# A change to a kernel

A Trainium2 kernel in raw Bass. Each change is traced through the code before it is run; then its result is given, and at the end why.

## The inputs

From the reference program:

~~~python
kernel_name = 'mk_xattn_ffn_d1_seqx_r4_f8a158'
~~~

The reference program's inputs, by name, type and shape:

~~~text
x: float32 [16, 112, 512]
ctx_2048: float32 [16, 375, 512]
mask_BxS2_bk0: bool [16, 375]
L0_ffn_gate_weight: float32 [64, 512]
L0_ffn_gate_up_proj: float32 [64, 384, 512]
L0_ffn_down_proj: float32 [64, 512, 192]
L0_ffn_similarity: float32 [64, 64]
~~~

## The kernel

This version passes the check below. Parts that the changes do not touch are left out, as marked.

~~~python
from contextlib import ExitStack
import concourse.bass as bass
from concourse import mybir
ALU = mybir.AluOpType
ACT = mybir.ActivationFunctionType
AX = mybir.AxisListType.X
F32 = mybir.dt.float32
F32R = mybir.dt.float32r
BF16 = mybir.dt.bfloat16
I32 = mybir.dt.int32
U32 = mybir.dt.uint32
U8 = mybir.dt.uint8
P = 128
B, T, D = 16, 112, 512
M, MK = 375, 3
MC = 128
MP = MK * MC
DK = D // P
E, TOPK, SELK = 64, 8, 4
THRESH = 0.5
F = 192
FR = F - P
TOK = B * T
LIST_PARTS = (2048, 16)
LIST = sum(LIST_PARTS)
FILLED = 1920
LINE = 16
NEAR = 640
PADS = 128
OVER = 128
PAD_LIST = E * LIST
ROWS = TOK + PADS
ROW = D + E
ENTERS = T * TOPK // P
NSENT = TOPK - SELK
MAX_OVER = 128
OVER_STEPS = TOK // OVER
SIZES = [(2, 3, 128), (8, 3, 112), (7, 3, 96), (17, 2, 128), (16, 2, 112), (12, 2, 96), (1, 2, 80)]
RANKED = [(nt, m) for n, nt, m in SIZES for _ in range(n)]
STATIC = len(RANKED)
CAP_STEPS = []
_first = 0
for _i, (_n, _nt, _m) in enumerate(SIZES):
    _first += _n
    _next = SIZES[_i + 1][1] * SIZES[_i + 1][2] if _i + 1 < len(SIZES) else 0
    CAP_STEPS.append((_first, _nt * _m - _next))
TILES_BEFORE = [sum(nt for nt, m in RANKED[:u]) for u in range(STATIC + 1)]
SUM_TILES = [sum(nt for nt, m in RANKED[i::2]) for i in range(2)]
WIDE = max(nt * m for nt, m in RANKED)
RAW1, LISTS, WTS, XGS = 3, 8, 4, 3
W1_PARTS = 3
W1_PART = DK * 2 * F // W1_PARTS
XS, CTXS, MASKS, STORED = 6, 3, 4, 3
assert STATIC == E - 1
EPS = 1e-5
SCALE = float(D) ** -0.5
NEG = 1e30
LOW_KEY = -87.33
class At:
    def __init__(self, n):
        self.n = n
        self.par, self.turn = n % 2, n // 2
        self.four, self.turn4 = n % 4, n // 4
    def on(self, ring):
        return self.n % ring
    def nth(self, ring):
        return self.n // ring
    def __sub__(self, lag):
        return At(self.n - lag)
class Unit:
    def __init__(self, n, g=None):
        self.loop = g is not None
        self.slot = n
        self.nt, self.m = RANKED[n] if n < STATIC else (1, OVER)
        self.rows = self.nt * self.m
        self.n = n if g is None else g + n
        self.t0 = TILES_BEFORE[n] if g is None else g + TILES_BEFORE[n]
        self.tile = TILES_BEFORE[n]
    def on(self, ring):
        return self.slot % ring
    def turn(self, ring):
        return self.n // ring if not self.loop else self.n - self.slot + self.slot // ring
    def turn_of_tile(self, ring, t):
        earlier = sum(1 for v in range(self.slot) if v % ring == self.slot % ring and RANKED[v][0] > t)
        return earlier if not self.loop else self.n - self.slot + earlier
    def sums(self):
        return self.slot % 2
    def landed(self, back):
        upto = max(self.slot - back + 1, 0)
        tiles = sum(nt for v, (nt, m) in enumerate(RANKED[:upto]) if v % 2 == (self.slot - back) % 2)
        return tiles * 16
    def landed_before(self):
        tiles = sum(nt for v, (nt, m) in enumerate(RANKED[:self.slot]) if v % 2 == self.slot % 2)
        return tiles * 16 if not self.loop else (self.n - self.slot + tiles) * 16
    def units_freed(self, ring):
        return self.n if self.loop else max(self.n - ring + 1, 0)
    def tiles_freed(self, ring):
        return self.t0 if self.loop else TILES_BEFORE[max(self.n - ring + 1, 0)]
def program(nc, x, ctx, ctxT, mask, gwT, w1, w2a, w2b, sim, out):
    table = nc.dram_tensor("list_table", (PAD_LIST + PADS, LINE), I32, kind="Internal").ap()
    second = nc.dram_tensor("second_sum", (ROWS, D), F32, kind="Internal").ap()
    normed = nc.dram_tensor("normed_tokens", (ROWS, ROW), F32, kind="Internal").ap()
    with ExitStack() as stack:
        def sb(name, shape, dt=F32):
            return stack.enter_context(nc.sbuf_tensor(name, shape, dt))
        def two(name, shape, dt=F32):
            return [sb(f"{name}{i}", shape, dt) for i in range(2)]
        early = ExitStack()
        def sb1(name, shape, dt=F32):
            return early.enter_context(nc.sbuf_tensor(name, shape, dt))
        def two1(name, shape, dt=F32):
            return [sb1(f"{name}{i}", shape, dt) for i in range(2)]
        def rstd_tiles(name):
            return {k: early.enter_context(nc.sbuf_tensor(f"rstd_{name}_{k}", [T, 1], F32)) for k in ("var", "log", "rough", "square", "half", "exact")}
        def sem(name):
            return stack.enter_context(nc.semaphore(name))
        def sems(name, n):
            return [sem(f"{name}{i}") for i in range(n)]
        def sem2(name):
            return [sem(f"{name}{i}") for i in range(2)]
        bank = [stack.enter_context(nc.psum_tensor(f"bank{i}", [P, 512], F32)) for i in range(8)]
        ident = sb("ident", [P, P])
        not_ident = sb("not_ident", [E, E])
        tri = sb("tri", [T, T], BF16)
        minus = sb("minus", [T, T], BF16)
        tri_incl = sb("tri_incl", [E, E], BF16)
        ones_b = sb("ones_b", [P, P], BF16)
        ones_f = sb("ones_f", [E, 1])
        col_i = sb("col_i", [P, MAX_OVER], I32)
        col = sb("col", [P, MAX_OVER])
        part_of = sb("part_of", [2, 1]); from_last = sb("from_last", [2, E]); list_base = sb("list_base", [2, E], BF16)
        spread_to = sb("spread_to", [T, P])
        turn_of = sb("turn_of", [T, P - T, ENTERS])
        column_is = sb("column_is", [T, ENTERS])
        cap_is = sb("cap_is", [E, len(SIZES)])
        cap = sb("cap", [E, 1])
        over_thr = sb("over_thr", [E, OVER_STEPS])
        over_row = sb("over_row", [1, MAX_OVER])
        row_i = sb("row_i", [P, 1], I32)
        row = sb("row", [P, 1])
        zeros = sb("zeros", [P, ROW])
        blank = sb("blank", [E, PADS, LINE], I32)
        sim_s = sb("sim_s", [E, E])
        gw_s = sb("gw_s", [P, DK, E])
        x1 = [sb(f"x1_{i}", [T, D]) for i in range(STORED)]
        xn2 = [sb(f"xn2_{i}", [T, D]) for i in range(STORED)]
        wd = [sb(f"wd{i}", [T, E]) for i in range(STORED)]
        slot8 = [sb(f"slot8_{i}", [P, ENTERS], I32) for i in range(4)]
        token = [sb(f"token_{i}", [P, ENTERS, LINE], I32) for i in range(4)]
        prim = sb("prim", [E, E]); pen = sb("pen", [E, E]); simd = sb("simd", [E, E])
        sime = sb("sime", [E, E]); cand = sb("cand", [E, E]); candm = sb("candm", [E, E])
        best = sb("best", [E, 8]); bidx = sb("bidx", [E, 8], U32); bidxf = sb("bidxf", [E, 1])
        cp = sb("cp", [E, 1]); tot = sb("tot", [E, 1]); sec = sb("sec", [E, 1])
        rep = sb("rep", [E, 1]); repl = sb("repl", [E, 1]); diff = sb("diff", [E, 1])
        ahead = sb("ahead", [E, E]); own_key = sb("own_key", [E, 1]); all_keys = sb("all_keys", [E, E])
        rank = sb("rank", [E, 1]); perm = sb("perm", [E, E])
        of_expert = sb("of_expert", [E, 4]); of_rank = sb("of_rank", [E, 4])
        over_is = sb("over_is", [E, OVER_STEPS]); nover = sb("nover", [E, 1]); nover_b = sb("nover_b", [E, 16], BF16)
        cum = sb("cum", [E, 1]); before_ = sb("before_", [E, 1]); begun = sb("begun", [E, MAX_OVER])
        owns = sb("owns", [E, MAX_OVER]); entry = sb("entry", [E, 1]); first = sb("first", [E, 1])
        over_at = sb("over_at", [1, MAX_OVER])
        prow = sb("prow", [1, 2 * E + 3 * MAX_OVER + 1], I32)
        raw1 = [sb(f"raw1_{i}", [P, DK * 2 * F]) for i in range(RAW1)]
        raw2 = two("raw2_", [P, 2, D])
        w1h = [sb("w1h0", [P, DK, 2 * F], F32R)]
        w1l = [sb("w1l0", [P, DK, 2 * F], F32R)]
        w2h = two("w2h", [P, 2, D], F32R)
        w2l = two("w2l", [P, D], F32R)
        lists = [sb(f"list{i}", [P, 3, LINE], I32) for i in range(LISTS)]
        over_list = sb("over_list", [P, 1], I32)
        wt = [sb(f"wt{i}", [P, 3]) for i in range(WTS)]
        xa = [sb1(f"x_in{i}", [T, D]) for i in range(XS)]
        ctxT_s = [sb1(f"ctxT_s{i}", [P, DK, MP]) for i in range(CTXS)]
        ctx_s = [sb1(f"ctx_s{i}", [MC, MK, D]) for i in range(CTXS)]
        mask_s = [sb1(f"mask_s{i}", [T, M], U8) for i in range(MASKS)]
        st_a = sb1("st_a", [T, 6]); mv_a = sb1("mv_a", [T, 2]); rstd_a = rstd_tiles("a")
        xn = two1("xn", [T, D])
        xnT = two1("xnT", [P, DK, T])
        madd = two1("madd", [T, M])
        shift_a = sb1("shift_a", [T, 1]); shift_c = sb1("shift_c", [T, 1])
        sc = two1("scores", [T, M])
        nmax = two1("nmax", [T, 1])
        pr = two1("probs", [T, MP])
        rsum = two1("rsum", [T, 1])
        pT = two1("probsT", [MC, MK, T])
        rinv = sb1("rinv", [T, 1]); rval = sb1("rval", [T, 1])
        st_c = sb1("st_c", [T, 6]); mv_c = sb1("mv_c", [T, 2]); rstd_c = rstd_tiles("c")
        xn2T = two1("xn2T", [P, DK, T])
        lmax = sb1("lmax", [T, 1])
        key = two1("key", [T, E + NSENT])
        key8 = sb1("key8", [T, TOPK])
        key4 = sb1("key4", [T, TOPK])
        rest = sb1("rest", [T, 2, E + NSENT])
        mk = two1("mk", [T, 2, E], BF16)
        run = two1("run", [T, 2, E], BF16)
# ... lines 196 to 211 left out
        ys = two("ys", [P, 3, D])
        const_pool = sem("const_pool"); const_dve = sem("const_dve"); const_in = sem("const_in")
        filled = sem("filled"); far_filled = sem("far_filled")
        x_in = sems("x_in", XS); ctxT_in = sems("ctxT_in", CTXS); ctx_in = sems("ctx_in", CTXS)
        mask_in = sems("mask_in", MASKS)
# ... lines 217 to 233 left out
        NORM, NORMED, SCORE, RESID, RENORM, TOP, PLACE, SLOTS = 1, 1, 1, 2, 1, 2, 2, 1
        def split_wait(eng, s, value):
            wait(eng, s, value)
            if not isinstance(value, int):
                eng.sem_inc(spacer, 1)
        def wait(eng, s, value):
            if not isinstance(value, int) or value > 0:
                eng.wait_ge(s, value)
        class Chain:
            count = 0
            def __init__(self, eng, s, told, n):
                self.eng, self.s, self.told, self.base, self.c = eng, s, told, n * told, 0
            def link(self, ins, tell=False, alone=False):
                if tell:
# ... lines 248 to 250 left out
                    if self.c < self.told:
                        (split_wait if alone else wait)(self.eng, self.s, self.base + self.c)
                else:
                    Chain.count += 1
# ... lines 255 to 257 left out
                    self.eng.wait_ge(linked, mine)
            def done(self):
                assert self.c == self.told, (self.c, self.told)
            @staticmethod
            def start_again(eng):
                if Chain.count:
                    eng.wait_ge(linked, Chain.count)
                    eng.sem_clear(linked)
                Chain.count = 0
        def taking_turns(slot, *stages):
            going = []
            batches(slot, *((lag, lambda b, stage=stage: going.append(stage(b))) for lag, stage in stages))
            while going:
                going = [chain for chain in going if next(chain, "ended") != "ended"]
        def phase1(eng, body):
            for n in range(-3, B + 5):
                body(At(n))
        def batches(slot, *stages):
            for lag, stage in stages:
                b = slot - lag
                if 0 <= b.n < B:
                    stage(b)
        LAST = Unit(STATIC)
        def turned(u, t):
            return bank[3 + (u.tile + t) % 2][:, 0:DK * u.m].rearrange("p (c t) -> p c t", c=DK)
        def y_bank(u, t):
            return bank[5 + (u.tile + t) % 3]
        def freed_before(u, t, ring):
            return u.t0 + t if u.loop else max(u.t0 + t - ring + 1, 0)
        def stage(do, n, *args):
            if 0 <= n < STATIC:
                do(Unit(n), *args)
        def early_stage(do, n, *args):
            if 0 <= n <= STATIC:
                do(Unit(n), *args)
        def overs_of(eng):
            eng.wait_ge(c_plan, PLAN)
            return eng.value_load(prow[0:1, NOVERS:NOVERS + 1], min_val=1, max_val=MAX_OVER - 1)
        def over_loop(eng, late, early):
            overs = overs_of(eng)
            with eng.Fori(0, overs) as g:
                late(Unit(STATIC, g))
                early(Unit(STATIC, g + 1))
            return overs
        block = stack.enter_context(nc.Block())
        @block.sync
        def _(sp):
            CLEAR_AT = [B - 1, B, B + 1]
            FILL_AT, FAR_AT = 1, range(2, 8)
            def load_x(b):
                wait(sp, c_resid, (b.n - XS) * RESID + 1)
                sp.dma_start(xa[b.on(XS)][:], x[b.n]).then_inc(x_in[b.on(XS)], 16)
            def load_mask(b):
                wait(sp, madd_s, b.n - MASKS + 1)
                sp.dma_start(mask_s[b.on(MASKS)][:], mask[b.n:b.n + 1].broadcast_to([T, M])).then_inc(mask_in[b.on(MASKS)], 16)
            def load_ctxT(b):
                wait(sp, score_ps, b.n - CTXS + 1)
                sp.dma_start(ctxT_s[b.on(CTXS)][:], ctxT[b.n]).then_inc(ctxT_in[b.on(CTXS)], 16)
            def load_ctx(b):
                wait(sp, read_ps, b.n - CTXS + 1)
                sp.dma_start(ctx_s[b.on(CTXS)][:], ctx[b.n]).then_inc(ctx_in[b.on(CTXS)], 16)
            def store(b):
                sp.wait_ge(c_resid, b.n * RESID + 1)
                sp.dma_start(out[b.n * T:(b.n + 1) * T, :], x1[b.on(STORED)][:]).then_inc(x1_out[b.on(STORED)], 16)
            def store_normed(b):
                sp.wait_ge(xn2_s, b.n + 1)
                sp.dma_start(normed[b.n * T:(b.n + 1) * T, 0:D], xn2[b.on(STORED)][:]).then_inc(xn2_out[b.on(STORED)], 16)
            def store_weights(b):
                sp.wait_ge(c_place, b.n * PLACE + 1)
                sp.dma_start(normed[b.n * T:(b.n + 1) * T, D:ROW], wd[b.on(STORED)][:]).then_inc(wd_out[b.on(STORED)], 16)
            def fill_lists(i, done):
                per_expert = table[0:PAD_LIST].rearrange("(e n) c -> e (n c)", e=E)
                sp.dma_start(per_expert[:, i * PADS * LINE:(i + 1) * PADS * LINE],
                             blank[:].rearrange("p n c -> p (n c)")).then_inc(done, 16)
            def fill(b):
                sp.wait_ge(const_pool, 2)
                for i in range(PADS // P):
                    sp.dma_start(out[TOK + i * P:TOK + (i + 1) * P, :], zeros[:, 0:D]).then_inc(filled, 16)
                    sp.dma_start(normed[TOK + i * P:TOK + (i + 1) * P, :], zeros[:]).then_inc(filled, 16)
                sp.wait_ge(const_pool, 3)
                for i in range(NEAR // PADS):
                    fill_lists(i, filled)
                sp.dma_start(table[PAD_LIST:PAD_LIST + PADS].rearrange("(o n) c -> o (n c)", o=1),
                             blank[0:1].rearrange("o n c -> o (n c)")).then_inc(filled, 16)
            def clear_sum(i):
                sp.dma_start(second[i * P:(i + 1) * P, :], zeros[:, 0:D]).then_inc(cleared_sum, 16)
            def slot(s):
                if s.n in CLEAR_AT:
                    for i in range(CLEAR_AT.index(s.n) * ROWS // P // len(CLEAR_AT), (CLEAR_AT.index(s.n) + 1) * ROWS // P // len(CLEAR_AT)):
                        clear_sum(i)
                batches(s, (-3, load_x), (-3, load_mask), (-2, load_ctxT), (-1, load_ctx))
                if s.n == -1:
                    sp.dma_start(gw_s[:], gwT).then_inc(const_in, 16)
                    sp.dma_start(sim_s[:], sim).then_inc(const_in, 16)
                if s.n == FILL_AT:
                    fill(s)
                if s.n in FAR_AT:
                    far = (FILLED - NEAR) // PADS
                    for i in range(far * FAR_AT.index(s.n) // len(FAR_AT), far * (FAR_AT.index(s.n) + 1) // len(FAR_AT)):
                        fill_lists(NEAR // PADS + i, far_filled)
                batches(s, (2, store), (3, store_normed), (5, store_weights))
            phase1(sp, slot)
            sp.wait_ge(c_plan, PLAN_STATIC)
            def weights_of(u):
                at = bass.ds(u.n - STATIC + 2 * E + MAX_OVER, 1) if u.loop else (
                    slice(E + u.n, E + u.n + 1) if u.n < STATIC else slice(2 * E + MAX_OVER, 2 * E + MAX_OVER + 1))
                return sp.value_load(prow[0:1, at], min_val=0, max_val=E - 1)
            def load_list(u):
                if u.loop:
                    split_wait(sp, kept, u.n - STATIC)
                    split_wait(sp, gathered[u.on(XGS)][0], u.turn_of_tile(XGS, 0) * 16)
                else:
                    wait(sp, scattered[u.sums()], u.landed(LISTS))
                if u.slot < STATIC:
                    at = sp.value_load(prow[0:1, u.n:u.n + 1], min_val=0, max_val=E - 1) * LIST
                else:
                    i = bass.ds(u.n - STATIC + 2 * E, 1) if u.loop else slice(2 * E, 2 * E + 1)
                    at = sp.value_load(prow[0:1, i], min_val=0, max_val=PAD_LIST)
                rows = table[bass.ds(at, u.rows), :].rearrange("(t p) c -> p t c", p=u.m)
                sp.dma_start(lists[u.on(LISTS)][0:u.m, 0:u.nt, :], rows).then_inc(list_in[u.on(LISTS)], 16)
            def load_w1(u):
                split_wait(sp, w1l_s, u.units_freed(RAW1))
                e = weights_of(u)
                for i in range(W1_PARTS):
                    part = slice(i * W1_PART, (i + 1) * W1_PART)
                    sp.dma_start(raw1[u.on(RAW1)][:, part], w1[bass.ds(e, 1), :, part].rearrange("a p f -> (a p) f")
                                 ).then_inc(w1_in[u.on(RAW1)], 16)
            def load_w2(u):
                split_wait(sp, w2l_s, u.units_freed(2))
                e = weights_of(u)
                sp.dma_start(raw2[u.on(2)][:, 0, :], w2a[bass.ds(e, 1)].rearrange("a p f -> (a p) f")).then_inc(w2_in[u.on(2)], 16)
                sp.dma_start(raw2[u.on(2)][0:FR, 1, :], w2b[bass.ds(e, 1)].rearrange("a p f -> (a p) f")).then_inc(w2_in[u.on(2)], 16)
            load_w1(Unit(0))
            load_w1(Unit(1))
            load_w2(Unit(0))
            for i in range(4):
                sp.wait_ge(tabled[i], B // 4 * ENTERS * 16)
            for n in range(4):
                load_list(Unit(n))
            load_w1(Unit(2))
            load_w2(Unit(1))
            for r in range(STATIC):
                if r + 4 == STATIC:
                    sp.wait_ge(c_plan, PLAN)
                early_stage(load_list, r + 4)
                if r > 0:
                    early_stage(load_w1, r + 2)
                early_stage(load_w2, r + 1) if r > 0 else None
            def next_over(u):
                load_list(u)
                load_w1(u)
                load_w2(u)
            overs = over_loop(sp, lambda u: None, next_over)
            sp.wait_ge(scattered[0], SUM_TILES[0] * 16)
            split_wait(sp, scattered[1], (overs + SUM_TILES[1]) * 16)
            sp.wait_ge(merged, 16)
            split_wait(sp, list_in[LAST.on(LISTS)], (overs + LAST.turn(LISTS) + 1) * 16)
            split_wait(sp, w1_in[LAST.on(RAW1)], (overs + LAST.turn(RAW1) + 1) * 16 * W1_PARTS)
            split_wait(sp, w2_in[LAST.on(2)], (overs + LAST.turn(2) + 1) * 32)
            split_wait(sp, gathered[LAST.on(XGS)][0], (overs + LAST.turn_of_tile(XGS, 0) + 1) * 16)
        @block.gpsimd
        def _(pool):
            nc.gpsimd.memset(ident[:], 0.0).then_inc(cleared, 1)
            pool.wait_ge(cleared, 1)
            nc.gpsimd.affine_select(out=ident[:], in_=ident[:], compare_op=ALU.not_equal, fill=1.0, base=0,
                                    pattern=[[-1, P]], channel_multiplier=1).then_inc(const_pool, 1)
            nc.gpsimd.memset(zeros[:], 0.0).then_inc(const_pool, 1)
            nc.gpsimd.memset(blank[:], 0).then_inc(cleared, 1)
            for i in range(4):
                nc.gpsimd.memset(token[i][:], 0).then_inc(cleared, 1)
            pool.wait_ge(cleared, 6)
            nc.gpsimd.iota(blank[:, :, 0], [[1, PADS]], base=TOK,
                           channel_multiplier=0).then_inc(const_pool, 1)
            nc.gpsimd.memset(tri[:], -1.0).then_inc(cleared, 1)
            nc.gpsimd.memset(tri_incl[:], 1.0).then_inc(cleared, 1)
            nc.gpsimd.memset(spread_to[:], 1.0).then_inc(cleared, 1)
            nc.gpsimd.memset(turn_of[:], 0.0).then_inc(cleared, 1)
            pool.wait_ge(cleared, 10)
            nc.gpsimd.affine_select(out=tri[:], in_=tri[:], compare_op=ALU.is_gt, fill=0.0, base=0,
                                    pattern=[[1, T]], channel_multiplier=-1).then_inc(const_pool, 1)
            nc.gpsimd.affine_select(out=tri_incl[:], in_=tri_incl[:], compare_op=ALU.is_ge, fill=0.0, base=0,
                                    pattern=[[1, E]], channel_multiplier=-1).then_inc(const_pool, 1)
            nc.gpsimd.memset(ones_b[:], 1.0).then_inc(const_pool, 1)
            nc.gpsimd.memset(minus[:], -1.0).then_inc(const_pool, 1)
            nc.gpsimd.memset(ones_f[:], 1.0).then_inc(const_pool, 1)
            nc.gpsimd.iota(col_i[:], [[1, MAX_OVER]], base=0, channel_multiplier=0).then_inc(const_pool, 1)
            nc.gpsimd.iota(row_i[:], [[0, 1]], base=0, channel_multiplier=1).then_inc(const_pool, 1)
            nc.gpsimd.affine_select(out=spread_to[:], in_=spread_to[:], compare_op=ALU.is_ge, fill=0.0, base=T * ENTERS,
                                    pattern=[[-ENTERS, P]], channel_multiplier=1).then_inc(cleared, 1)
            nc.gpsimd.affine_select(out=turn_of[:], in_=turn_of[:], compare_op=ALU.not_equal, fill=1.0, base=0,
                                    pattern=[[-ENTERS, P - T], [-1, ENTERS]], channel_multiplier=1).then_inc(const_pool, 1)
            for i in range(4):
                nc.gpsimd.iota(token[i][:, :, 0], [[1, ENTERS]], base=T * (i - 4) - T * ENTERS,
                               channel_multiplier=ENTERS).then_inc(cleared, 1)
            pool.wait_ge(cleared, 15)
            nc.gpsimd.affine_select(out=spread_to[:], in_=spread_to[:], compare_op=ALU.is_ge, fill=0.0,
                                    base=-T * ENTERS + ENTERS - 1, pattern=[[ENTERS, P]], channel_multiplier=-1
                                    ).then_inc(const_pool, 1)
            for i in range(4):
                nc.gpsimd.iota(token[i][0:T, :, 0], [[0, ENTERS]], base=T * (i - 4), channel_multiplier=1).then_inc(const_pool, 1)
            for p in range(2):
                for i in range(NSENT):
                    nc.gpsimd.memset(key[p][:, E + i:E + i + 1], float(i + 1)).then_inc(const_pool, 1)
            for p in range(2):
                nc.gpsimd.memset(pr[p][:, M:MP], 0.0).then_inc(const_pool, 1)
            for i in range(NSENT):
                nc.gpsimd.memset(key4[:, SELK + i:SELK + i + 1], float(i + 1)).then_inc(const_pool, 1)
            nc.gpsimd.memset(of_expert[:], 0.0).then_inc(const_pool, 1)
            nc.gpsimd.memset(run[0][:], 0.0).then_inc(const_pool, 1)
            def enter(b):
                if b.n == 0:
                    pool.wait_ge(filled, FILLS * 16)
                if b.n == NEAR // T:
                    pool.wait_ge(far_filled, (FILLED - NEAR) // PADS * 16)
                split_wait(pool, c_slots, (b.n + 1) * SLOTS)
                for k in range(ENTERS):
                    pool.indirect_dma_start(table, bass.IndirectOffsetOnAxis(ap=slot8[b.four][:, k:k + 1], axis=0),
                                            token[b.four][:, k, :], None).then_inc(tabled[b.four], 16)
            phase1(pool, lambda s: batches(s, (4, enter)))
            for i in range(STORED):
                stores = len(range(i, B, STORED))
                pool.wait_ge(xn2_out[i], stores * 16)
                pool.wait_ge(wd_out[i], stores * 16)
                pool.wait_ge(x1_out[i], stores * 16)
            pool.wait_ge(cleared_sum, ROWS // P * 16)
            pool.wait_ge(c_plan, PLAN_STATIC)
            def gather(u):
                split_wait(pool, list_in[u.on(LISTS)], (u.turn(LISTS) + 1) * 16)
                split_wait(pool, xT_ps, u.tiles_freed(XGS))
                split_wait(pool, wt_s, u.units_freed(XGS))
                for t in range(u.nt):
                    pool.indirect_dma_start(xg[u.on(XGS)][0:u.m, t, :], None, normed,
                                            bass.IndirectOffsetOnAxis(ap=lists[u.on(LISTS)][0:u.m, t, 0:1], axis=0)
                                            ).then_inc(gathered[u.on(XGS)][t], 16)
            def weights(u):
                for t in range(u.nt):
                    split_wait(pool, gathered[u.on(XGS)][t], (u.turn_of_tile(XGS, t) + 1) * 16)
                split_wait(pool, ys_s, u.tiles_freed(WTS))
                if u.slot < STATIC:
                    at = slice(u.n, u.n + 1)
                else:
                    first_over = 2 * E + 2 * MAX_OVER
                    at = bass.ds(u.n - STATIC + first_over, 1) if u.loop else slice(first_over, first_over + 1)
                e = pool.value_load(prow[0:1, at], min_val=0, max_val=E - 1)
                nc.gpsimd.tensor_copy(wt[u.on(WTS)][0:u.m, 0:u.nt],
                                      xg[u.on(XGS)][0:u.m, 0:u.nt, bass.ds(e + D, 1)].rearrange("p t o -> p (t o)")
                                      ).then_inc(wt_s, 1)
            def scatter(u):
                split_wait(pool, scattered[u.sums()], u.landed_before())
                for t in range(u.nt):
                    split_wait(pool, ys_s, u.t0 + t + 1)
                    pool.indirect_dma_start((out, second)[u.sums()], bass.IndirectOffsetOnAxis(ap=lists[u.on(LISTS)][0:u.m, t, 0:1], axis=0),
                                            ys[u.on(2)][0:u.m, t, :], None, compute_op=ALU.add).then_inc(scattered[u.sums()], 16)
            gather(Unit(0))
            gather(Unit(1))
            weights(Unit(0))
            for r in range(STATIC + 2):
                if r + 2 == STATIC:
                    pool.wait_ge(c_plan, PLAN)
                early_stage(gather, r + 2)
                early_stage(weights, r + 1)
                stage(scatter, r - 2)
            def keep_list(u):
                split_wait(pool, scattered[u.sums()], u.landed_before())
                nc.gpsimd.tensor_copy(over_list[:], lists[u.on(LISTS)][:, 0, 0:1]).then_inc(kept, 1)
            def scatter_over(u):
                split_wait(pool, kept, u.n - STATIC + 1)
                split_wait(pool, ys_s, u.t0 + 1)
                pool.indirect_dma_start(second, bass.IndirectOffsetOnAxis(ap=over_list[:], axis=0),
                                        ys[u.on(2)][0:u.m, 0, :], None, compute_op=ALU.add).then_inc(scattered[u.sums()], 16)
            overs = overs_of(pool)
# ... lines 529 to 534 left out
            split_wait(pool, scattered[1], (overs + SUM_TILES[1]) * 16)
            pool.dma_start(out[0:TOK, :], second[0:TOK, :], accum_op=ALU.add, max_dma_last_dim=8192).then_inc(merged, 16)
        @block.vector
        def _(dve):
            v = nc.vector
            def norm(b):
# ... lines 541 to 545 left out
                yield from ch.link(v.tensor_scalar(rstd_a["var"][:], mv_a[:, 1:2], EPS, None, ALU.add), tell=True)
                ch.done()
            def newton(ch, r):
                yield from ch.link(v.tensor_tensor(r["square"][:], r["rough"][:], r["rough"][:], ALU.mult))
                yield from ch.link(v.tensor_scalar(r["half"][:], r["square"][:], r["var"][:], -0.5, ALU.mult, ALU.mult))
                yield from ch.link(v.scalar_tensor_tensor(r["exact"][:], r["half"][:], 1.5, r["rough"][:], ALU.add, ALU.mult))
            def normed_x(b):
                ch = Chain(dve, c_normed, NORMED, b.n)
                dve.wait_ge(rough_a, (b.n + 1) * 2)
                yield from newton(ch, rstd_a)
                yield from ch.link(v.tensor_scalar(shift_a[:], mv_a[:, 0:1], -1.0, rstd_a["exact"][:], ALU.mult, ALU.mult), tell=True)
                ch.done()
            def norm_and_scale(b):
                yield from norm(b)
                yield from normed_x(b)
            def score(b):
# ... lines 562 to 567 left out
                yield from ch.link(v.tensor_reduce(nmax[b.par][:], sc[b.par][:], AX, ALU.max, negate=True), tell=True)
                ch.done()
            def resid(b):
                ch = Chain(dve, c_resid, RESID, b.n)
# ... lines 572 to 580 left out
                yield from ch.link(v.tensor_scalar(rstd_c["var"][:], mv_c[:, 1:2], EPS, None, ALU.add), tell=True)
                ch.done()
            def renormed_x(b):
                ch = Chain(dve, c_renorm, RENORM, b.n)
                dve.wait_ge(rough_c, (b.n + 1) * 2)
                wait(dve, xn2_s, b.n)
                yield from newton(ch, rstd_c)
                yield from ch.link(v.tensor_scalar(shift_c[:], mv_c[:, 0:1], -1.0, rstd_c["exact"][:], ALU.mult, ALU.mult), tell=True)
                ch.done()
            def top(b):
                ch = Chain(dve, c_top, TOP, b.n)
# ... lines 592 to 604 left out
                yield from ch.link(v.tensor_tensor(run[1 - b.par][:], run[b.par][:], mk[b.par][:], ALU.add), tell=True)
                ch.done()
            def place_entries(b):
                ch = Chain(dve, c_place, PLACE, b.n)
# ... lines 609 to 620 left out
                yield from ch.link(v.tensor_scalar(last8[:], column_is[:], placed8[:, TOPK - 1:TOPK], None, ALU.mult), tell=True)
                ch.done()
            def publish(b):
                ch = Chain(dve, c_slots, SLOTS, b.n)
                dve.wait_ge(spread_ps, b.n + 1)
                wait(dve, tabled[b.four], b.turn4 * ENTERS * 16)
                yield from ch.link(v.tensor_scalar(slot8[b.four][:], bank[7][:, 0:ENTERS], -1.0, float(PAD_LIST), ALU.mult, ALU.add))
                yield from ch.link(v.tensor_scalar(token[b.four][:, :, 0], token[b.four][:, :, 0], 4 * T, None, ALU.add), tell=True)
                ch.done()
            def constants():
                dve.wait_ge(const_pool, CONSTS)
                dve.wait_ge(const_in, 32)
                v.tensor_copy(col[:], col_i[:]).then_inc(const_dve, 1)
# ... lines 634 to 662 left out
            def turns(*chains):
                going = list(chains)
                while going:
                    going = [c for c in going if next(c, "ended") != "ended"]
# ... lines 667 to 677 left out
            def ranks():
                yield from ch.link(v.tensor_copy(tot[:], bank[0][0:E, 80:81]))
                yield from ch.link(v.scalar_tensor_tensor(all_keys[:], bank[0][0:E, 128:192], float(E), col[0:E, 0:E], ALU.mult, ALU.subtract))
                yield from ch.link(v.tensor_scalar(own_key[:], tot[:], float(E), row[0:E], ALU.mult, ALU.subtract))
                yield from ch.link(v.tensor_scalar(ahead[:], all_keys[:], own_key[:], None, ALU.is_gt))
                yield from ch.link(v.tensor_reduce(rank[:], ahead[:], AX, ALU.add))
                yield from ch.link(v.tensor_scalar(perm[:], col[0:E, 0:E], rank[:], None, ALU.is_equal))
            def replaceable():
                yield from ch.link(v.tensor_copy(cp[:], bank[0][0:E, 64:65]))
                yield from ch.link(v.tensor_copy(of_expert[:, 1:2], bank[0][0:E, 80:81]))
                yield from ch.link(v.tensor_tensor(sec[:], of_expert[:, 1:2], cp[:], ALU.is_gt))
                yield from ch.link(v.tensor_scalar(rep[:], cp[:], 0.0, sec[:], ALU.is_le, ALU.mult))
            def static_rows():
                yield from ch.link(v.tensor_copy(prow[:, 0:2 * E], bank[0][0:1, 256:256 + 2 * E]), tell=True)
            def overs():
                yield from ch.link(v.tensor_copy(of_rank[:], bank[0][0:E, 192:196]))
                yield from ch.link(v.tensor_scalar(over_is[:], over_thr[:], of_rank[:, 1:2], None, ALU.is_lt))
                yield from ch.link(v.tensor_reduce(nover[:], over_is[:], AX, ALU.add))
                yield from ch.link(v.tensor_scalar(nover_b[:], ones_b[0:E, 0:16], nover[:], None, ALU.mult), tell=True)
            def over_rows():
# ... lines 698 to 702 left out
                yield from ch.link(v.scalar_tensor_tensor(first[:], before_[:], -float(OVER), entry[:], ALU.mult, ALU.add))
                yield from ch.link(v.tensor_scalar(of_rank[:, 3:4], first[:], -float(PAD_LIST), None, ALU.add), tell=True)
            def over_row_values():
                yield from ch.link(v.tensor_scalar(prow[:, NOVERS:NOVERS + 1], bank[0][0:1, 224:225], 1.0, None, ALU.max))
                yield from ch.link(v.tensor_tensor(over_at[:], plan_row[0:1, 384:512], over_row[:], ALU.mult))
                yield from ch.link(v.scalar_tensor_tensor(prow[:, 2 * E:2 * E + MAX_OVER], plan_row[0:1, 0:MAX_OVER], float(PAD_LIST),
                                                          over_at[:], ALU.add, ALU.add))
                yield from ch.link(v.tensor_copy(prow[:, 2 * E + MAX_OVER:2 * E + 3 * MAX_OVER],
                                                 plan_row[0:1, MAX_OVER:3 * MAX_OVER]), tell=True)
# ... lines 712 to 719 left out
            turns(over_row_values())
            ch.done()
            def h_gate(u):
                W = u.rows
                dve.wait_ge(silu_s, u.n * 2 + 1)
                dve.wait_ge(gu_ps, u.n * 3 + 2)
                wait(dve, hh_s, u.n)
                wait(dve, hl_s, u.n)
                v.tensor_tensor(h[:, 0, 0:W], sg[:, 0, 0:W], bank[1][:, 0:W], ALU.mult).then_inc(h_s, 1)
            def h_rest(u):
                W = u.rows
                dve.wait_ge(silu_s, u.n * 2 + 2)
                dve.wait_ge(gu_ps, u.n * 3 + 3)
                v.tensor_tensor(h[0:FR, 1, 0:W], sg[0:FR, 1, 0:W], bank[2][FR:P, 0:W], ALU.mult).then_inc(h_s, 1)
                v.tensor_tensor(h[FR:P, 1, 0:W], sg[0:FR, 1, 0:W], bank[2][FR:P, 0:W], ALU.mult).then_inc(h_s, 1)
            def h_low(u):
                W = u.rows
                dve.wait_ge(h_s, u.n * 3 + 3)
                dve.wait_ge(hh_s, u.n + 1)
                wait(dve, y_ps, u.tiles_freed(2))
                v.tensor_tensor(hl[u.on(2)][:, :, 0:W], h[:, :, 0:W], hh[u.on(2)][:, :, 0:W].bitcast(F32),
                                ALU.subtract).then_inc(hl_s, 1)
# ... lines 742 to 749 left out
            def w1_low(u):
                dve.wait_ge(w1h_s, u.n + 1)
                wait(dve, gu_ps, u.units_freed(2) * 3)
                v.tensor_tensor(w1l[u.on(2)][:].rearrange("p c f -> p (c f)"), raw1[u.on(RAW1)][:],
                                w1h[u.on(2)][:].rearrange("p c f -> p (c f)").bitcast(F32), ALU.subtract).then_inc(w1l_s, 1)
            def w2_low(u):
                dve.wait_ge(w2h_s, u.n + 1)
                wait(dve, y_ps, u.tiles_freed(2))
                b = u.on(2)
                v.tensor_tensor(w2l[b][:], raw2[b][:, 0, :], w2h[b][:, 0, :].bitcast(F32), ALU.subtract)
                v.tensor_tensor(w2h[b][FR:P, 1, :], raw2[b][0:FR, 1, :], w2h[b][0:FR, 1, :].bitcast(F32),
                                ALU.subtract).then_inc(w2l_s, 1)
# ... lines 762 to 771 left out
            def late(u):
                h_gate(u)
                w2_low(u)
                h_rest(u)
                h_low(u)
            def next_over(u):
                x_low(u, (0,))
                w1_low(u)
            over_loop(dve, late, next_over)
        @block.scalar
        def _(act):
            a = nc.scalar
            def copy_pT(b):
                act.wait_ge(pT_ps, b.n + 1)
                wait(act, read_ps, b.n - 1)
                a.copy(pT[b.par][:], bank[2][0:MC, 0:MK * T].rearrange("p (c t) -> p c t", c=MK)).then_inc(pT_sb, 1)
            def copy_xn2T(b):
                act.wait_ge(xn2T_ps, b.n + 1)
                wait(act, logit_ps, b.n - 1)
                a.copy(xn2T[b.par][:], bank[4][:, 0:DK * T].rearrange("p (c t) -> p c t", c=DK)).then_inc(xn2T_sb, 1)
            def exps(b):
                act.wait_ge(c_top, b.n * TOP + 1)
                wait(act, c_place, (b.n - 1) * PLACE)
                a.activation(eall[b.par][:], key[b.par][:, 0:E], ACT.Exp, accum_out=esum[b.par][:]).then_inc(exps_sb, 1)
            def mask_add(b):
                act.wait_ge(mask_in[b.on(MASKS)], (b.nth(MASKS) + 1) * 16)
                wait(act, c_score, (b.n - 1) * SCORE)
                a.activation(madd[b.par][:], mask_s[b.on(MASKS)][:], ACT.Copy, scale=NEG, bias=-NEG).then_inc(madd_s, 1)
            def norm_x(b):
                act.wait_ge(c_normed, (b.n + 1) * NORMED)
                wait(act, xnT_ps, b.n - 1)
                a.activation(xn[b.par][:], xa[b.on(XS)][:], ACT.Identity, bias=shift_a[:], scale=rstd_a["exact"][:]).then_inc(xn_s, 1)
            def norm_x1(b):
                act.wait_ge(c_renorm, (b.n + 1) * RENORM)
                wait(act, xn2T_ps, b.n - STORED + 1)
                wait(act, xn2_out[b.on(STORED)], b.nth(STORED) * 16)
                a.activation(xn2[b.on(STORED)][:], x1[b.on(STORED)][:], ACT.Identity, bias=shift_c[:], scale=rstd_c["exact"][:]).then_inc(xn2_s, 1)
            def exp_scores(b):
                act.wait_ge(c_score, (b.n + 1) * SCORE)
                wait(act, c_resid, (b.n - 1) * RESID)
                wait(act, pT_ps, b.n - 1)
                a.activation(pr[b.par][:, 0:M], sc[b.par][:], ACT.Exp, bias=nmax[b.par][:],
                             accum_out=rsum[b.par][:]).then_inc(probs_sb, 1)
            def copy_xnT(b):
                act.wait_ge(xnT_ps, b.n + 1)
                wait(act, score_ps, b.n - 1)
                a.copy(xnT[b.par][:], bank[0][:, 0:DK * T].rearrange("p (c t) -> p c t", c=DK)).then_inc(xnT_sb, 1)
            def rough(s, c, links, r):
                def stage(b):
                    act.wait_ge(c, (b.n + 1) * links)
                    a.activation(r["log"][:], r["var"][:], ACT.Ln).then_inc(s, 1)
                    act.wait_ge(s, b.n * 2 + 1)
                    a.activation(r["rough"][:], r["log"][:], ACT.Exp, scale=-0.5).then_inc(s, 1)
                return stage
# ... lines 826 to 830 left out
            def silu_gate(u):
                W = u.rows
                act.wait_ge(gu_ps, u.n * 3 + 1)
                wait(act, h_s, u.n * 3)
                a.activation(sg[:, 0, 0:W], bank[0][:, 0:W], ACT.Silu).then_inc(silu_s, 1)
            def silu_rest(u):
                W = u.rows
                act.wait_ge(gu_ps, u.n * 3 + 3)
                a.activation(sg[0:FR, 1, 0:W], bank[2][0:FR, 0:W], ACT.Silu).then_inc(silu_s, 1)
            def h_high(u):
                W = u.rows
                act.wait_ge(h_s, u.n * 3 + 3)
                wait(act, y_ps, u.tiles_freed(2))
                a.copy(hh[u.on(2)][:, :, 0:W], h[:, :, 0:W]).then_inc(hh_s, 1)
# ... lines 845 to 851 left out
            def x_high(u, ts):
                wait(act, gu_ps, u.units_freed(2) * 3)
                for t in ts:
                    if t < u.nt:
                        act.wait_ge(xT_ps, u.t0 + t + 1)
                        a.copy(xh[u.on(2)][:, :, t * u.m:(t + 1) * u.m], turned(u, t)).then_inc(xh_s, 1)
            def w1_high(u):
                act.wait_ge(w1_in[u.on(RAW1)], (u.turn(RAW1) + 1) * 16 * W1_PARTS)
                wait(act, gu_ps, u.units_freed(2) * 3)
                a.copy(w1h[u.on(2)][:].rearrange("p c f -> p (c f)"), raw1[u.on(RAW1)][:]).then_inc(w1h_s, 1)
            def w2_high(u):
                act.wait_ge(w2_in[u.on(2)], (u.turn(2) + 1) * 32)
                wait(act, y_ps, u.tiles_freed(2))
                b = u.on(2)
                a.copy(w2h[b][:, 0, :], raw2[b][:, 0, :])
                a.copy(w2h[b][0:FR, 1, :], raw2[b][0:FR, 1, :]).then_inc(w2h_s, 1)
# ... lines 868 to 879 left out
            def late(u):
                silu_gate(u)
                w2_high(u)
                silu_rest(u)
                h_high(u)
                y_out(u)
            def next_over(u):
                x_high(u, (0,))
                w1_high(u)
            over_loop(act, late, next_over)
        @block.tensor
        def _(pe):
            pe.wait_ge(const_pool, 1)
            def turn_probs(b):
                pe.wait_ge(probs_sb, b.n + 1)
                wait(pe, pT_sb, b.n)
                for c in range(MK):
                    mm = pe.transpose(bank[2][0:MC, c * T:(c + 1) * T], pr[b.par][:, c * MC:(c + 1) * MC], ident[0:T, 0:T])
                mm.then_inc(pT_ps, 1)
            def turn_xn2(b):
                pe.wait_ge(xn2_s, b.n + 1)
                wait(pe, xn2T_sb, b.n)
                for c in range(DK):
                    mm = pe.transpose(bank[4][:, c * T:(c + 1) * T], xn2[b.on(STORED)][:, c * P:(c + 1) * P], ident[0:T, 0:T])
                mm.then_inc(xn2T_ps, 1)
# ... lines 905 to 934 left out
            def spread(b):
                pe.wait_ge(c_place, (b.n + 1) * PLACE)
                wait(pe, c_slots, b.n * SLOTS)
                pe.matmul(bank[7][:, 0:ENTERS], ident[0:T, :], placed8[:, 0:ENTERS], start=True, stop=False)
                pe.matmul(bank[7][:, 0:ENTERS], spread_to[:], last8[:], start=False, stop=True).then_inc(spread_ps, 1)
            def turn_xn(b):
                pe.wait_ge(xn_s, b.n + 1)
                wait(pe, xnT_sb, b.n)
                for c in range(DK):
                    mm = pe.transpose(bank[0][:, c * T:(c + 1) * T], xn[b.par][:, c * P:(c + 1) * P], ident[0:T, 0:T])
                mm.then_inc(xnT_ps, 1)
            def slot(s):
                if s.n == 1:
                    pe.wait_ge(const_pool, CONSTS)
                if s.n == 2:
                    pe.wait_ge(const_in, 32)
                    pe.wait_ge(const_dve, DVE_CONSTS)
                stages(s)
# ... lines 953 to 973 left out
            def turn_rows(u, ts):
                for t in ts:
                    if t < u.nt:
                        pe.wait_ge(gathered[u.on(XGS)][t], (u.turn_of_tile(XGS, t) + 1) * 16)
                        wait(pe, xl_s, freed_before(u, t, 2))
                        for c in range(DK):
                            mm = pe.transpose(turned(u, t)[:, c, :], xg[u.on(XGS)][0:u.m, t, c * P:(c + 1) * P],
                                              ident[0:u.m, 0:u.m])
                        mm.then_inc(xT_ps, 1)
            def gate_up(u, m):
                W = u.rows
                b = u.on(2)
                pe.wait_ge(w1l_s, u.n + 1)
                pe.wait_ge(xl_s, u.t0 + u.nt)
                if m == 0:
                    wait(pe, silu_s, u.n * 2)
                else:
                    wait(pe, h_s, u.n * 3)
                for c in range(DK):
                    wh, wl = w1h[b][:, c, m * P:(m + 1) * P], w1l[b][:, c, m * P:(m + 1) * P]
                    mh, ml = xh[b][:, c, 0:W], xl[b][:, c, 0:W]
                    pe.matmul(bank[m][:, 0:W], wh, mh, start=(c == 0), stop=False)
                    pe.matmul(bank[m][:, 0:W], wh, ml, start=False, stop=False)
                    mm = pe.matmul(bank[m][:, 0:W], wl, mh, start=False, stop=(c == DK - 1))
                mm.then_inc(gu_ps, 1)
            def down(u):
                b = u.on(2)
                pe.wait_ge(hl_s, u.n + 1)
                pe.wait_ge(w2l_s, u.n + 1)
                for t in range(u.nt):
                    wait(pe, ys_s, freed_before(u, t, 3))
                    s = slice(t * u.m, (t + 1) * u.m)
                    o = y_bank(u, t)[0:u.m, :]
                    pe.matmul(o, hh[b][:, 0, s], w2h[b][:, 0, :], start=True, stop=False)
                    pe.matmul(o, hh[b][:, 0, s], w2l[b][:], start=False, stop=False)
                    pe.matmul(o, hl[b][:, 0, s], w2h[b][:, 0, :], start=False, stop=False)
                    pe.matmul(o, hh[b][:, 1, s], w2h[b][:, 1, :], start=False, stop=False)
                    pe.matmul(o, hl[b][:, 1, s], w2h[b][:, 1, :], start=False, stop=True).then_inc(y_ps, 1)
            turn_rows(Unit(0), (0, 1, 2))
            for r in range(STATIC):
                early_stage(turn_rows, r + 1, (0, 1))
                stage(gate_up, r, 0)
                early_stage(turn_rows, r + 1, (2,))
                stage(gate_up, r, 1)
                stage(gate_up, r, 2)
                stage(down, r - 1)
            down(Unit(STATIC - 1))
            def late(u):
                for m in range(3):
                    gate_up(u, m)
                down(u)
            over_loop(pe, late, lambda u: turn_rows(u, (0,)))
DVE_CONSTS = 13 + len(CAP_STEPS)
CONSTS = 20 + 3 * NSENT
FILLS = 2 * PADS // P + NEAR // PADS + 1
NOVERS = 2 * E + 3 * MAX_OVER
PLAN_STATIC, PLAN = 2, 5
def kernel(x, ctx_2048, mask_BxS2_bk0, L0_ffn_gate_weight, L0_ffn_gate_up_proj, L0_ffn_down_proj, L0_ffn_similarity):
    import numpy as np
    import concourse.bacc as bacc
    from concourse.bass_utils import run_bass_kernel_spmd
    ctx = np.pad(np.asarray(ctx_2048), ((0, 0), (0, MP - M), (0, 0)))
    ctxT = ctx.transpose(0, 2, 1).reshape(B, DK, P, MP).transpose(0, 2, 1, 3)
    ctx = ctx.reshape(B, MK, MC, D).transpose(0, 2, 1, 3)
    gwT = np.asarray(L0_ffn_gate_weight).T.reshape(DK, P, E).transpose(1, 0, 2)
    gu = np.asarray(L0_ffn_gate_up_proj)
    gate, up = gu[:, :F], gu[:, F:]
    w1 = np.concatenate([gate[:, :P], up[:, :P], gate[:, P:], up[:, P:]], axis=1)
    w1 = w1.transpose(0, 2, 1).reshape(E, DK, P, 2 * F).transpose(0, 2, 1, 3).reshape(E, P, DK * 2 * F)
    w2 = np.asarray(L0_ffn_down_proj).transpose(0, 2, 1)
    data = {
        "in_x": np.asarray(x), "in_ctx": ctx, "in_ctxT": ctxT,
        "in_mask": np.asarray(mask_BxS2_bk0), "in_gwT": gwT, "in_w1": w1,
        "in_w2a": w2[:, :P], "in_w2b": w2[:, P:], "in_sim": np.asarray(L0_ffn_similarity),
    }
    data = {k: np.ascontiguousarray(a) for k, a in data.items()}
    nc = bacc.Bacc("TRN2", target_bir_lowering=False, num_devices=1)
    args = [nc.dram_tensor(k, a.shape, mybir.dt.from_np(a.dtype), kind="ExternalInput").ap() for k, a in data.items()]
    args.append(nc.dram_tensor("out_rows", (ROWS, D), F32, kind="ExternalOutput").ap())
    program(nc, *args)
    rows = run_bass_kernel_spmd(nc, [data], core_ids=[0]).results[0]["out_rows"]
    return rows[:TOK].reshape(B, T, D)
~~~

## The check

Each version is built for the chip and then run in the instruction-level simulator with its race detector on. The run must end, and the outputs must be finite and agree with the reference within bounds. A version can fail by a data race, a semaphore race, a deadlock, NaN or inf, wrong values, a read of memory that it has not written, or a refusal by the build. The simulator fills memory that was never written with NaN and refuses most reads of bytes that still belong to an earlier tile. The race detector takes semaphore waits and drains, with what follows from them, as order. Queue order serves between TensorE's matmuls and transposes, except in the row-tile case below; on another engine it does not order a compute instruction's write after an earlier compute instruction's read, whatever the distance. It also counts as data races, when nothing orders them, two engines on one PSUM bank and 32-partition quadrant, reads included; two matmuls from different row tiles of one tiling mode into one bank and quadrant; and two Pool instructions in which different Q7 cores both read or both write the same 16 partitions, the cores being counted from each operand's start partition. A wait on an engine's compute instruction covers its earlier compute instructions. Most reads of SBUF or PSUM bytes last written under another tensor's name are refused, padding included.

## Change 1, to the kernel above

~~~diff
--- before.py
+++ after.py
@@ -25,8 +25,9 @@
 LIST = sum(LIST_PARTS)
 FILLED = 1920
 LINE = 16
+BLANKS = 128
 NEAR = 640
-PADS = 128
+PADS = 512
 OVER = 128
 PAD_LIST = E * LIST
 ROWS = TOK + PADS
@@ -97,7 +98,7 @@
     def tiles_freed(self, ring):
         return self.t0 if self.loop else TILES_BEFORE[max(self.n - ring + 1, 0)]
 def program(nc, x, ctx, ctxT, mask, gwT, w1, w2a, w2b, sim, out):
-    table = nc.dram_tensor("list_table", (PAD_LIST + PADS, LINE), I32, kind="Internal").ap()
+    table = nc.dram_tensor("list_table", (PAD_LIST + BLANKS, LINE), I32, kind="Internal").ap()
     second = nc.dram_tensor("second_sum", (ROWS, D), F32, kind="Internal").ap()
     normed = nc.dram_tensor("normed_tokens", (ROWS, ROW), F32, kind="Internal").ap()
     with ExitStack() as stack:
@@ -139,7 +140,7 @@
         row_i = sb("row_i", [P, 1], I32)
         row = sb("row", [P, 1])
         zeros = sb("zeros", [P, ROW])
-        blank = sb("blank", [E, PADS, LINE], I32)
+        blank = sb("blank", [P, BLANKS, LINE], I32)
         sim_s = sb("sim_s", [E, E])
         gw_s = sb("gw_s", [P, DK, E])
         x1 = [sb(f"x1_{i}", [T, D]) for i in range(STORED)]
@@ -326,18 +327,20 @@
                 sp.wait_ge(c_place, b.n * PLACE + 1)
                 sp.dma_start(normed[b.n * T:(b.n + 1) * T, D:ROW], wd[b.on(STORED)][:]).then_inc(wd_out[b.on(STORED)], 16)
             def fill_lists(i, done):
+                quarter = P // (PADS // BLANKS)
+                source = blank[i % (PADS // BLANKS) * quarter:(i % (PADS // BLANKS) + 1) * quarter].rearrange("p n c -> p (n c)")
                 per_expert = table[0:PAD_LIST].rearrange("(e n) c -> e (n c)", e=E)
-                sp.dma_start(per_expert[:, i * PADS * LINE:(i + 1) * PADS * LINE],
-                             blank[:].rearrange("p n c -> p (n c)")).then_inc(done, 16)
+                for e in range(0, E, quarter):
+                    sp.dma_start(per_expert[e:e + quarter, i * BLANKS * LINE:(i + 1) * BLANKS * LINE], source).then_inc(done, 16)
             def fill(b):
                 sp.wait_ge(const_pool, 2)
                 for i in range(PADS // P):
                     sp.dma_start(out[TOK + i * P:TOK + (i + 1) * P, :], zeros[:, 0:D]).then_inc(filled, 16)
                     sp.dma_start(normed[TOK + i * P:TOK + (i + 1) * P, :], zeros[:]).then_inc(filled, 16)
-                sp.wait_ge(const_pool, 3)
-                for i in range(NEAR // PADS):
+                sp.wait_ge(const_pool, 2 + PADS // BLANKS)
+                for i in range(NEAR // BLANKS):
                     fill_lists(i, filled)
-                sp.dma_start(table[PAD_LIST:PAD_LIST + PADS].rearrange("(o n) c -> o (n c)", o=1),
+                sp.dma_start(table[PAD_LIST:PAD_LIST + BLANKS].rearrange("(o n) c -> o (n c)", o=1),
                              blank[0:1].rearrange("o n c -> o (n c)")).then_inc(filled, 16)
             def clear_sum(i):
                 sp.dma_start(second[i * P:(i + 1) * P, :], zeros[:, 0:D]).then_inc(cleared_sum, 16)
@@ -352,9 +355,9 @@
                 if s.n == FILL_AT:
                     fill(s)
                 if s.n in FAR_AT:
-                    far = (FILLED - NEAR) // PADS
+                    far = (FILLED - NEAR) // BLANKS
                     for i in range(far * FAR_AT.index(s.n) // len(FAR_AT), far * (FAR_AT.index(s.n) + 1) // len(FAR_AT)):
-                        fill_lists(NEAR // PADS + i, far_filled)
+                        fill_lists(NEAR // BLANKS + i, far_filled)
                 batches(s, (2, store), (3, store_normed), (5, store_weights))
             phase1(sp, slot)
             sp.wait_ge(c_plan, PLAN_STATIC)
@@ -426,8 +429,11 @@
             for i in range(4):
                 nc.gpsimd.memset(token[i][:], 0).then_inc(cleared, 1)
             pool.wait_ge(cleared, 6)
-            nc.gpsimd.iota(blank[:, :, 0], [[1, PADS]], base=TOK,
-                           channel_multiplier=0).then_inc(const_pool, 1)
+            quarter = P // (PADS // BLANKS)
+            for i in range(PADS // BLANKS):
+                nc.gpsimd.iota(blank[i * quarter:(i + 1) * quarter, :, 0], [[1, BLANKS]], base=TOK + i * BLANKS,
+                               channel_multiplier=0).then_inc(const_pool, 1)
+            pool.wait_ge(const_pool, 2 + PADS // BLANKS)
             nc.gpsimd.memset(tri[:], -1.0).then_inc(cleared, 1)
             nc.gpsimd.memset(tri_incl[:], 1.0).then_inc(cleared, 1)
             nc.gpsimd.memset(spread_to[:], 1.0).then_inc(cleared, 1)
@@ -468,7 +474,7 @@
                 if b.n == 0:
                     pool.wait_ge(filled, FILLS * 16)
                 if b.n == NEAR // T:
-                    pool.wait_ge(far_filled, (FILLED - NEAR) // PADS * 16)
+                    pool.wait_ge(far_filled, (FILLED - NEAR) // BLANKS * 2 * 16)
                 split_wait(pool, c_slots, (b.n + 1) * SLOTS)
                 for k in range(ENTERS):
                     pool.indirect_dma_start(table, bass.IndirectOffsetOnAxis(ap=slot8[b.four][:, k:k + 1], axis=0),
@@ -1024,8 +1030,8 @@
                 down(u)
             over_loop(pe, late, lambda u: turn_rows(u, (0,)))
 DVE_CONSTS = 13 + len(CAP_STEPS)
-CONSTS = 20 + 3 * NSENT
-FILLS = 2 * PADS // P + NEAR // PADS + 1
+CONSTS = 19 + PADS // BLANKS + 3 * NSENT
+FILLS = 2 * PADS // P + NEAR // BLANKS * 2 + 1
 NOVERS = 2 * E + 3 * MAX_OVER
 PLAN_STATIC, PLAN = 2, 5
 def kernel(x, ctx_2048, mask_BxS2_bk0, L0_ffn_gate_weight, L0_ffn_gate_up_proj, L0_ffn_down_proj, L0_ffn_similarity):
~~~

### Trace

1. Diff in order.
 - Constants: `BLANKS = 128` is new; `PADS` goes 128 to 512, so `ROWS` goes 1920 to 2304.
 - `table` keeps PAD_LIST + 128 rows; `second` and `normed` grow with `ROWS`, and so does `out_rows`.
 - `blank` goes from [64, 128, 16] to [128, 128, 16] I32.
 - `fill_lists` takes a 32-partition source chosen by `i % 4` and issues two DMAs.
 - `fill` waits `const_pool` for 6, and loops and slices use `BLANKS`.
 - The far loop uses `BLANKS`.
 - Pool: four iotas on 32 partitions each replace one, followed by a wait on `const_pool`.
 - `enter`: new `far_filled` count. Module end: new `CONSTS` and `FILLS`.

2. Space. `blank` takes 128*16*4 = 8192 bytes per partition in both versions, since an allocation reserves its bytes on all 128 partitions whatever its first dimension. SBUF does not grow. The DRAM growth is 384 rows in three tensors, under 3 MB.

3. Is every byte of `blank` written before it is read? `memset(blank[:], 0)` covers 128 partitions and increments `cleared`. Increments before the wait: ident memset 1, blank 2, four token memsets 6. `pool.wait_ge(cleared, 6)` therefore puts the memset before every iota. Iota i writes `blank[32i:32i+32, :, 0]`, values 1792 + 128i to 1792 + 128i + 127. The last, i=3, ends at 2303, and ROWS is 2304, so the largest index is in range.

4. Do the shifted iotas clash between Q7 cores? Counted from the operand's start, iota 1 uses cores 0 and 1 on partitions 32 to 63, where the memsets of `zeros`, `blank` and `token` used cores 2 and 3. All of those precede the sixth `cleared` increment, and a wait on an instruction covers earlier ones, so the wait separates them. The ident `affine_select` is also earlier. Between iotas, partitions are 0-31, 32-63, 64-95, 96-127: no 16-partition block is shared. Afterwards `memset(tri[:], -1.0)` uses cores by native partitions on 0 to 111, so core 2 would write partitions 32-47 that core 0 wrote. The added `pool.wait_ge(const_pool, 2 + PADS // BLANKS)` is 6: ident 1, zeros 2, iotas 3 to 6. It is met only when the fourth iota is done. The Trainium skill's GPSIMD page says consecutive Pool instructions are no barrier between the cores; this wait is the kind of order it asks for. The iota operands start at 0, 32, 64, 96 in SBUF and have the old dtype and step.

5. Does the count of `const_pool` still fit? After the iotas (6): tri, tri_incl, ones_b, minus, ones_f, col_i, row_i reach 13; turn_of 14; spread_to 15; four token iotas 19; keys 2*4 give 27; `pr` 29; key4 33; of_expert and run 35. `CONSTS` = 19 + 4 + 12 = 35. All printed increments are Pool's. SP's wait for 2 still names ident and zeros, and 6 names the last iota, so no other increment can meet it early. `cleared` still runs to 10 and 15: 6 + 4, then spread_to 11 and four token iotas 15.

6. DMA shapes. For i=0 the source is `blank[0:32]` as [32, 2048]; destinations are experts 0-31 and 32-63, columns 0 to 2047. For i=3 the source is partitions 96-127, columns 6144 to 8191. For i=4 the source is again partitions 0-31, columns 8192 to 10239. For i=14 the quarter is 2, columns 28672 to 30719, that is list positions 1792 to 1919, inside LIST = 2064. The two halves cover all 64 experts. The source partition comes from dim 0, and the free run is contiguous; 32 partitions split evenly over 16 engines.

7. `filled`. The pad loop runs 512//128 = 4 times with two DMAs: 8. Near: 5 blocks with two DMAs: 10. PAD list: 1. Total 19. `FILLS` = 8 + 10 + 1 = 19, waited as 304. The pad loop covers rows 1792 to 2303 of `out` and `normed`, weights included because `zeros` is 576 wide.

8. `far_filled`. far = 1280//128 = 10. Six slots take blocks 0; 1-2; 3-4; 5; 6-7; 8-9, passed as 5+i, hence 5 to 14. That is 20 DMAs, 320. The wait is 10*2*16 = 320. It comes at b = 640//112 = 5, before any position of 640 or more: batches 0 to 4 end at position 559. SP issues these DMAs without waiting for batch 5's entry: they fall at slots 2 to 7, and batch 5 enters at slot 9. No cycle is added.

9. Could an entry write meet an unfinished near fill? `enter` at b=0 waits for the full 304 before the first indirect DMA, on the same Pool queue as all later ones. Full counts of 16 each mean all data landed.

10. `second` and `cleared_sum`. CLEAR_AT thirds with 18 blocks: 0-5, 6-11, 12-17; 18 DMAs. Pool waits `ROWS // P * 16` = 288, and rows 0 to 2303 are covered. The new scatter targets 1920 to 2303 are therefore zeroed in `second`, and in `out` by step 7. Final merge reads only `second[0:TOK]`, and the host takes `rows[:TOK]`.

11. Table reads. A static unit reads at most 384 rows from a list base, and the PAD list reads at PAD_LIST + 0 to 127, allocated and filled from `blank[0:1]` with rows 1792 to 1919. Does a scatter now repeat an index? A tile is at most 128 consecutive list positions, whose pads differ mod 512. Across three tiles, up to 384 positions, pads also differ, so the tiles of a unit share no pad row. For m=112, tile 1's position 112 to 223 formerly wrapped onto tile 0's pad rows; now it does not. Units of the same sum are separated by `landed_before`.

12. Are other uses of `PADS` affected? The printed ones are `ROWS`, the pad loop and the quarter expressions, all consistent. Lines such as `place_entries` and `link` are partly left out; nothing printed gives them a use of `PADS`.

13. Weighing: counts agree everywhere, and all new bytes are written before use. The riskiest new access is the iotas at partitions 32, 64 and 96 on shifted cores, closed by `pool.wait_ge(cleared, 6)` before and the added `const_pool` wait after. The forecast is a pass.

Verdict before the run: it passes the check (chance of passing: 93 in 100).

### Result

The version passed the check. It also gave the right result on a Trainium2 chip.

## Why change 1 passed

A near version failed with a data race:

~~~text
RaceCondition: Serialization hazard (Pool instruction with Q7 core 0 writing SBUF partitions 32-47 then Pool instruction with Q7 core 2 writing SBUF partitions 32-47): the earlier instruction is Pool instruction #15 and engine Pool is only synchronized with Pool instructions through #13 when the current instruction issues; two Q7 cores both reading, or both writing, the same 16 SBUF partitions at the same time can corrupt data and hang the Pool engine (seen on trn2 hardware). Make the Pool engine wait for the earlier instruction's completion before it issues the current one.
Earlier instruction:
[cut]
~~~

From that version to this one:

~~~diff
--- before.py
+++ after.py
@@ -434,4 +434,5 @@
                 nc.gpsimd.iota(blank[i * quarter:(i + 1) * quarter, :, 0], [[1, BLANKS]], base=TOK + i * BLANKS,
                                channel_multiplier=0).then_inc(const_pool, 1)
+            pool.wait_ge(const_pool, 2 + PADS // BLANKS)
             nc.gpsimd.memset(tri[:], -1.0).then_inc(cleared, 1)
             nc.gpsimd.memset(tri_incl[:], 1.0).then_inc(cleared, 1)
~~~

The place most likely to break is the split of one Pool iota into four. The settled rule counts Q7 cores from the start partition of the operand. The iota on `blank[32:64]` therefore writes partitions 32-47 with core 0, whereas `memset(tri[:], -1.0)` starts at 0 and writes them with core 2.

The Trainium skill's GPSIMD page says that consecutive Pool instructions are no barrier between the cores. In this version `pool.wait_ge(const_pool, 2 + PADS // BLANKS)` closes the gap: its value is 6, made up of ident, zeros and four iotas.

The near version differs only in lacking that wait, and its message states the rule: core 0, then core 2, writing 32-47, with Pool synchronized only through #13. Instruction #15 is likely the iota with `i` = 1, and the later one likely the memset of `tri`; the excerpt names neither. On the other side, `pool.wait_ge(cleared, 6)` orders the earlier native-core memsets before the shifted iotas.

The kernel before the change needed no such wait after the iota: its single iota on `blank` started at partition 0, so core k stayed on partitions 16k to 16k+15 there and in the memsets that follow.

The counts agree too: `FILLS` is 19, the far fills are 20, `CONSTS` is 35.

The trace in hindsight. The forecast was right. Step 4 decided it: it named partitions 32-47 with cores 0 and 2, the partitions and cores of the near version's message, and the wait that separates them.

Step 11 is partly false: "tile 1's position 112 to 223 formerly wrapped onto tile 0's pad rows". The period was 128, so only positions 128 to 223 wrapped, to 0 to 95; 112 to 127 did not.

Step 12's list, "`ROWS`, the pad loop and the quarter expressions", is incomplete: `PADS` also stands in both `const_pool` waits, the iota loop, `CONSTS` and `FILLS`. Steps 4, 5 and 7 counted those correctly.

Step 12 left the omitted lines open; the pass settles for this run that they caused no failure. The chip run was right as well.

To carry over. When a Pool instruction is split so that its operands start at partitions other than 0, recount which Q7 core touches each group of 16 partitions, and check that a completion wait or an explicit drain stands between it and its Pool neighbours on both sides in which a different core does the same there (both read or both write).
